# Rebalancing the last round of pass 1 between transposed and pre-laid row groups, and weaving the load order of the final two rounds

A Trainium2 kernel in raw Bass, reviewed for correctness before it was run.

## The reference

~~~python
import numpy as np
import jax
import jax.numpy as jnp
def _softmax(x, axis=-1):
    return jax.nn.softmax(x, axis=axis)
def _gelu(x):
    return jax.nn.gelu(x, approximate=True)
def _silu(x):
    return jax.nn.silu(x)
def _sigmoid(x):
    return jax.nn.sigmoid(x)
def _layernorm(x, axis=-1, eps=1e-05):
    m = jnp.mean(x, axis=axis, keepdims=True)
    v = jnp.var(x, axis=axis, keepdims=True)
    return (x - m) / jnp.sqrt(v + eps)
def _scatter_add(tgt, idx, src, axis=0):
    return tgt.at[idx].add(src)
def _segment_sum(src, seg, n):
    return jax.ops.segment_sum(src, seg, n)
kernel_name = 'mk_adj_resnorm_d2_adj_r2_3c1c17'
def setup_inputs(seed: int=0):
    np.random.seed(seed)
    _w = jnp.asarray
    def _rec_inputs():
        import jax
        import jax.numpy as jnp
        _gk = jax.random.key(seed)
        x = 0.0001732 + 1 * jax.random.normal(jax.random.fold_in(_gk, 1), (5120, 64), jnp.float32)
        _a = jax.random.bernoulli(jax.random.fold_in(_gk, 2), 0.000390625, (5120, 5120))
        _af = _a.astype(jnp.float32)
        _af = _af * jax.random.uniform(jax.random.fold_in(_gk, 3), (5120, 5120), jnp.float32, 0.05, 0.02)
        adj = _af
        return (x, adj)
    x, adj = _rec_inputs()
    def _L0_gnn_setup():
        import jax, jax.numpy as jnp
        import numpy as np
        N_USERS = 2048
        N_ITEMS = 3072
        EMB = 64
        LN_EPS = 1e-05
        key = jax.random.key(seed)
        ks = jax.random.split(key, 10)
        N = N_USERS + N_ITEMS
        ego = jax.random.normal(ks[0], (N, EMB), jnp.float32)
        adj = (jax.random.uniform(ks[1], (N, N), jnp.float32) < 0.01).astype(jnp.float32) * 0.02
        xav = float(np.sqrt(6.0 / (EMB + EMB)))
        W_u = jax.random.uniform(ks[2], (EMB, EMB), jnp.float32, -xav, xav)
        W_i = jax.random.uniform(ks[3], (EMB, EMB), jnp.float32, -xav, xav)
        diag_u = jax.random.uniform(ks[4], (N_USERS,), jnp.float32, 0.99, 1.01)
        diag_i = jax.random.uniform(ks[5], (N_ITEMS,), jnp.float32, 0.99, 1.01)
        par_u = jax.random.uniform(ks[6], (2,), jnp.float32, 0.0, 0.99)
        par_i = jax.random.uniform(ks[7], (2,), jnp.float32, 0.0, 0.99)
        ln_gamma = jnp.ones((EMB,), jnp.float32)
        ln_beta = jnp.zeros((EMB,), jnp.float32)
        return {'ego_embeddings': ego, 'adj': adj, 'W_u': W_u, 'diag_u': diag_u, 'par_u': par_u, 'W_i': W_i, 'diag_i': diag_i, 'par_i': par_i, 'ln_gamma': ln_gamma, 'ln_beta': ln_beta}
    _L0_gnn_all = _L0_gnn_setup()
    _L0_gnn_in = {k: v for k, v in _L0_gnn_all.items() if k in ('W_u', 'diag_u', 'par_u', 'W_i', 'diag_i', 'par_i', 'ln_gamma', 'ln_beta')}
    del _L0_gnn_all
    def _L1_gnn_setup():
        import jax, jax.numpy as jnp
        import numpy as np
        N, D, H = (8192, 64, 128)
        GAIN = 0.2
        key = jax.random.key(seed)
        ks = jax.random.split(key, 6)
        X = jax.random.normal(ks[0], (N, D), dtype=jnp.float32)
        t = jax.random.uniform(ks[1], (1,), dtype=jnp.float32)
        Wt = jax.random.uniform(ks[2], (N, N), dtype=jnp.float32)
        B = GAIN * jnp.eye(D, dtype=jnp.float32) + 0.01 * jax.random.normal(ks[3], (D, D), dtype=jnp.float32)
        W1 = jax.random.normal(ks[4], (D + 1, H), dtype=jnp.float32) * (1.0 / np.sqrt(D + 1))
        b1 = jnp.zeros((H,), dtype=jnp.float32)
        W2 = jax.random.normal(ks[5], (H, D), dtype=jnp.float32) * (1.0 / np.sqrt(H))
        b2 = jnp.zeros((D,), dtype=jnp.float32)
        return {'X': X, 't': t, 'Wt': Wt, 'B': B, 'W1': W1, 'b1': b1, 'W2': W2, 'b2': b2}
    _L1_gnn_all = _L1_gnn_setup()
    _L1_gnn_in = {k: v for k, v in _L1_gnn_all.items() if k in ('t', 'B', 'W1', 'b1', 'W2', 'b2')}
    del _L1_gnn_all
    return {'x': x, 'adj': adj, 'L0_gnn_W_u': _L0_gnn_in['W_u'], 'L0_gnn_diag_u': _L0_gnn_in['diag_u'], 'L0_gnn_par_u': _L0_gnn_in['par_u'], 'L0_gnn_W_i': _L0_gnn_in['W_i'], 'L0_gnn_diag_i': _L0_gnn_in['diag_i'], 'L0_gnn_par_i': _L0_gnn_in['par_i'], 'L0_gnn_ln_gamma': _L0_gnn_in['ln_gamma'], 'L0_gnn_ln_beta': _L0_gnn_in['ln_beta'], 'L1_gnn_t': _L1_gnn_in['t'], 'L1_gnn_B': _L1_gnn_in['B'], 'L1_gnn_W1': _L1_gnn_in['W1'], 'L1_gnn_b1': _L1_gnn_in['b1'], 'L1_gnn_W2': _L1_gnn_in['W2'], 'L1_gnn_b2': _L1_gnn_in['b2']}
def reference(x, adj, L0_gnn_W_u, L0_gnn_diag_u, L0_gnn_par_u, L0_gnn_W_i, L0_gnn_diag_i, L0_gnn_par_i, L0_gnn_ln_gamma, L0_gnn_ln_beta, L1_gnn_t, L1_gnn_B, L1_gnn_W1, L1_gnn_b1, L1_gnn_W2, L1_gnn_b2):
    import jax
    import jax.numpy as jnp
    def _L0_gnn_ref(ego_embeddings, adj, W_u, diag_u, par_u, W_i, diag_i, par_i, ln_gamma, ln_beta):
        import jax, jax.numpy as jnp
        import numpy as np
        N_USERS = 2048
        N_ITEMS = 3072
        EMB = 64
        LN_EPS = 1e-05
        nu = diag_u.shape[0]
        res = ego_embeddings
        ego_u = ego_embeddings[:nu]
        ego_i = ego_embeddings[nu:]
        u = par_u[0] * par_u[1] * (diag_u[:, None] * ego_u @ W_u) + ego_u
        i = par_i[0] * par_i[1] * (diag_i[:, None] * ego_i @ W_i) + ego_i
        e = jnp.concatenate([u, i], axis=0)
        h = adj @ (adj.T @ e)
        mu = jnp.mean(h, axis=-1, keepdims=True)
        var = jnp.var(h, axis=-1, keepdims=True)
        out = (h - mu) * jax.lax.rsqrt(var + LN_EPS) * ln_gamma + ln_beta + res
        return out
    def _L1_gnn_ref(X, t, Wt, B, W1, b1, W2, b2):
        import jax, jax.numpy as jnp
        import numpy as np
        N, D, H = (8192, 64, 128)
        GAIN = 0.2
        n = X.shape[0]
        tcol = jnp.broadcast_to(t.reshape(1, 1), (n, 1))
        h = jnp.tanh(jnp.concatenate([X, tcol], axis=1) @ W1 + b1)
        u_intra = h @ W2 + b2
        XB = X @ B.T
        u_comm = Wt @ XB - jnp.sum(Wt, axis=1, keepdims=True) * XB
        return u_intra + u_comm
    x = _layernorm(x + _L0_gnn_ref(x, adj, L0_gnn_W_u, L0_gnn_diag_u, L0_gnn_par_u, L0_gnn_W_i, L0_gnn_diag_i, L0_gnn_par_i, L0_gnn_ln_gamma, L0_gnn_ln_beta), axis=-1)
    x = _layernorm(x + _L1_gnn_ref(x, L1_gnn_t, adj, L1_gnn_B, L1_gnn_W1, L1_gnn_b1, L1_gnn_W2, L1_gnn_b2), axis=-1)
    return x
_drawn_inputs = setup_inputs
def setup_inputs(seed=0):
    import zlib
    import numpy as np
    out = dict(_drawn_inputs(seed))
    spreads = {'L0_gnn_ln_gamma': (1.0, 0.2),
     'L0_gnn_ln_beta': (0.0, 0.1),
     'L1_gnn_b1': (0.0, 0.1),
     'L1_gnn_b2': (0.0, 0.1)}
    factors = {'L0_gnn_diag_u': 8.0, 'L0_gnn_W_i': 6.973, 'L0_gnn_diag_i': 8.0, 'L1_gnn_B': 2.731}
    for name, (base, spread) in spreads.items():
        noise = np.random.default_rng([zlib.crc32(name.encode()), seed]).standard_normal(out[name].shape)
        drawn = base * np.exp(spread * noise) if base else spread * noise
        out[name] = jnp.asarray(drawn.astype(out[name].dtype))
    for name, factor in factors.items():
        out[name] = (out[name] * factor).astype(out[name].dtype)
    return out
~~~

## The kernel before

This version passed the check below.

~~~python
from contextlib import ExitStack
import concourse.bass as bass
from concourse import mybir
F32 = mybir.dt.float32
BF16 = mybir.dt.bfloat16
ALU = mybir.AluOpType
ACT = mybir.ActivationFunctionType
AX = mybir.AxisListType
P = 128
D = 64
N = 5120
HALVES = 2
CHUNKS = 5
TILES = 4
BANK = TILES * P
ROWS8 = TILES * HALVES
HIDDEN = 128
N_USERS = 2048
USER_CHUNKS = N_USERS // BANK
PANELS = CHUNKS * TILES
SLOTS = TILES
GROUPS = CHUNKS * TILES
PIECE = HALVES * HALVES * BANK
PANEL = CHUNKS * PIECE
STAGES = 2
GROUP = HALVES * HALVES * P
BUFFERS = 4
ROUNDS = PANELS // SLOTS
EPS = 1e-5
CHUNK_ORDER = [CHUNKS - 1] + list(range(CHUNKS - 1))
BATCHES = [(CHUNKS - 1, 0, 1), (CHUNKS - 1, 1, TILES)] + [(c, 0, TILES) for c in range(CHUNKS - 1)]
NORMS = 2 * len(BATCHES)
def spread(count, parts):
    return [count * (n + 1) // parts - count * n // parts for n in range(parts)]
class Plan:
    def __init__(self, loaded_pairs):
        self.loaded_pairs = loaded_pairs
        self.loaded = [(c, t + i) for c, t in loaded_pairs for i in range(2)]
        self.turned = [(c, t) for c in range(CHUNKS) for t in range(TILES) if (c, t) not in self.loaded]
        self.pairs = len(loaded_pairs)
        self.segments = len(self.turned) // 2 or CHUNKS
        self.loaded_in = spread(len(self.loaded), self.segments)
        self.second_in = spread(CHUNKS * HALVES - 2, self.segments)
        self.sums_in = spread(self.pairs, self.segments)
    def order_of_use(self):
        order, i = [], 0
        for segment, count in enumerate(self.loaded_in):
            used = [("piece", c) for c, _ in self.turned[2 * segment:2 * segment + 2]]
            used += [("pair", (i + n) // 2) for n in range(count)]
            i += count
            order += [item for item in dict.fromkeys(used) if item not in order]
        return order + [("piece", c) for c in range(CHUNKS) if ("piece", c) not in order]
    def order_of_release(self):
        order, i, part = [], 0, 0
        for second, loaded in zip(self.second_in, self.loaded_in):
            order += [("piece", CHUNK_ORDER[n // HALVES]) for n in range(part, part + second) if n % HALVES]
            order += [("pair", n // 2) for n in range(i, i + loaded) if n % 2]
            part += second
            i += loaded
        return order + [("piece", c) for c in CHUNK_ORDER if ("piece", c) not in order]
REGULAR = Plan([(1, 0), (1, 2), (3, 0), (3, 2), (4, 2)])
LAST = Plan([(c, t) for c in range(CHUNKS) for t in (0, 2)])
def plan_of(k):
    return LAST if isinstance(k, int) and k == ROUNDS - 1 else REGULAR
def gnn_kernel(nc, adj, adj_rows, x, matrices, columns, lines, out):
    with ExitStack() as ctx:
        def sb(name, shape, dt=F32):
            return ctx.enter_context(nc.sbuf_tensor(name, shape, dt))
        def sem(name):
            return ctx.enter_context(nc.semaphore(name))
        ring = sb("ring", [P, SLOTS * PANEL])
        xrow = sb("xrow", [P, CHUNKS * BANK])
        e_ht = sb("e_ht", [P, CHUNKS * BANK])
        scratch = sb("scratch", [P, BUFFERS * 2 * GROUP + STAGES * GROUP])
        sums_part = sb("sums_part", [P, PANELS * GROUPS * HALVES])
        rowsum = sb("rowsum", [P, GROUPS * HALVES])
        ident = sb("ident", [P, P])
        stacked = sb("stacked", [P, D])
        columns_sb = sb("columns_sb", [P, columns.shape[1]])
        lines_sb = sb("lines_sb", [P, lines.shape[0]])
        par_prod = sb("par_prod", [P, 2])
        scale = sb("scale", [P, GROUPS * HALVES])
        b1_t = sb("b1_t", [P, 1])
        eps_sb = sb("eps_sb", [P, 1])
        table_warm = sb("table_warm", [P, 2])
        yt_sb = sb("yt_sb", [P, HALVES * P])
        y_sb = sb("y_sb", [P, HALVES * D])
        acc = ctx.enter_context(nc.psum_tensor("acc", [P, CHUNKS, BANK], F32))
        bank_a = ctx.enter_context(nc.psum_tensor("bank_a", [P, BANK], F32))
        bank_v = ctx.enter_context(nc.psum_tensor("bank_v", [P, BANK], F32))
        bank_y = ctx.enter_context(nc.psum_tensor("bank_y", [P, BANK], F32))
        def piece(slot, c, f, h):
            at = slot * PANEL + c * PIECE + (f * HALVES + h) * BANK
            return ring[:, at:at + BANK]
        stage_at = BUFFERS * 2 * GROUP
        matrices_sb = scratch[:, stage_at:stage_at + 2 * P]
        w_ui = matrices_sb[:, 0:P]
        w_ii = matrices_sb[:, P:2 * P]
        widths = [P, HIDDEN, D, GROUPS * HALVES, 1, 1, 1]
        ends = [sum(widths[:n + 1]) for n in range(len(widths))]
        bb, w1_sb, w2_sb, diag_sb, w1_t, b1_sb, b2_sb = (columns_sb[:, e - w:e] for w, e in zip(widths, ends))
        gamma_sb = lines_sb[:, 0:D]
        beta_sb = lines_sb[:, D:2 * D]
        par_sb = lines_sb[:, 2 * D:2 * D + 4]
        t_sb = lines_sb[:, 2 * D + 4:2 * D + 5]
        zeros = scratch[:, stage_at + 2 * P:stage_at + 2 * P + BANK // 2].bitcast(BF16)
        xb = scratch[:, 0:CHUNKS * BANK]
        work = scratch[:, CHUNKS * BANK:(CHUNKS + 1) * BANK]
        th = scratch[:, (CHUNKS + 1) * BANK:(CHUNKS + 2) * BANK]
        xb_stage = scratch[:, (CHUNKS + 2) * BANK:(CHUNKS + 2) * BANK + SLOTS * HALVES * D]
        norm_at = (CHUNKS + 2) * BANK + SLOTS * HALVES * D
        def norm_part(n, first, width):
            at = norm_at + (n % 2) * ROWS8 * 10 + first * ROWS8
            return scratch[:, at:at + width * ROWS8]
        def stats(n):
            return norm_part(n, 0, 6)
        def moments(n):
            return norm_part(n, 6, 2)
        def deviation(n):
            return norm_part(n, 8, 1)
        def inverse(n):
            return norm_part(n, 9, 1)
        xt = ring[:, 3 * PANEL:3 * PANEL + CHUNKS * BANK]
        def chunk(tile, c):
            return tile[:, c * BANK:(c + 1) * BANK]
        def rows(ap):
            return ap.rearrange("p (k d) -> p k d", d=D)
        def e_tile(c, t, h):
            at = c * BANK + (t * HALVES + h) * D
            return e_ht[:, at:at + D]
        def turned(r, h):
            at = stage_at + (r % STAGES) * GROUP + h * HALVES * P
            return scratch[:, at:at + HALVES * P]
        def turn_bank(r, h):
            return (bank_v if r % 2 else bank_a)[:, h * HALVES * P:(h + 1) * HALVES * P]
        def buffer(k, u, m):
            return (u * plan_of(k).pairs + m) % BUFFERS
        def uses(k, u, m):
            return k * (SLOTS * REGULAR.pairs // BUFFERS) + ((u * plan_of(k).pairs + m) // BUFFERS + 1)
        def loaded_pair(k, u, m):
            at = buffer(k, u, m) * 2 * GROUP
            return scratch[:, at:at + 2 * GROUP]
        def loaded(k, u, i, h):
            at = (i % 2) * GROUP + h * HALVES * P
            return loaded_pair(k, u, i // 2)[:, at:at + HALVES * P]
        def sum_column(c, t, h):
            return (c * TILES + t) * HALVES + h
        def tanh_part(n):
            return (work if n % 2 else th)[:, :]
        yt_ps = bank_y[:, 0:HALVES * P]
        y_ps = bank_y[:, HALVES * P:HALVES * P + HALVES * D]
        x_loaded = sem("x_loaded")
        small_loaded = sem("small_loaded")
        landed = [[sem(f"landed_{s}_{c}") for c in range(CHUNKS)] for s in range(SLOTS)]
        rows_landed = [sem(f"rows_landed_{m}") for m in range(BUFFERS)]
        rows_used = sem("rows_used")
        rows_summed = sem("rows_summed")
        ident_ready = sem("ident_ready")
        zeros_ready = sem("zeros_ready")
        scale_step = sem("scale_step")
        x_turned = sem("x_turned")
        xt_copied = sem("xt_copied")
        xw_ready = sem("xw_ready")
        xw_scaled = sem("xw_scaled")
        e_ready = sem("e_ready")
        x2_step = sem("x2_step")
        act_turned = sem("act_turned")
        dve_turned = sem("dve_turned")
        act_copied = sem("act_copied")
        dve_copied = sem("dve_copied")
        first_done = sem("first_done")
        yt_copied = sem("yt_copied")
        y_summed = sem("y_summed")
        y_copied = sem("y_copied")
        second_done = sem("second_done")
        rowsum_ready = sem("rowsum_ready")
        ht_copied = sem("ht_copied")
        h_turned = sem("h_turned")
        stats_ready = sem("stats_ready")
        moments_ready = sem("moments_ready")
        deviation_ready = sem("deviation_ready")
        inverse_ready = sem("inverse_ready")
        centred = sem("centred")
        normed = sem("normed")
        gamma_step = sem("gamma_step")
        x1_turned = sem("x1_turned")
        x1t_copied = sem("x1t_copied")
        xb_ready = sem("xb_ready")
        xb_copied = sem("xb_copied")
        xb_staged = sem("xb_staged")
        third_done = sem("third_done")
        hidden_ready = sem("hidden_ready")
        tanh_ready = sem("tanh_ready")
        mlp_done = sem("mlp_done")
        scaled_xb = sem("scaled_xb")
        base_ready = sem("base_ready")
        ut_copied = sem("ut_copied")
        u_turned = sem("u_turned")
        z_ready = sem("z_ready")
        z_centred = sem("z_centred")
        z_normed = sem("z_normed")
        stored = sem("stored")
        block = ctx.enter_context(nc.Block())
        @block.sync
        def _(sp):
            sp.dma_start(xrow[:, :], x).then_inc(x_loaded, 16)
            sp.dma_start(matrices_sb[:, :], matrices).then_inc(small_loaded, 16)
            sp.dma_start(columns_sb[:, :], columns).then_inc(small_loaded, 16)
            sp.dma_start(lines_sb[:, :], lines.partition_broadcast(P)).then_inc(small_loaded, 16)
            def load(panel, slot, c):
                at = slot * PANEL + c * PIECE
                sp.dma_start(ring[:, at:at + PIECE], adj[bass.ds((panel * CHUNKS + c) * P, P), :]
                             ).then_inc(landed[slot][c], 16)
            def load_rows(k, u, m):
                pair = k * (SLOTS * REGULAR.pairs) + (u * plan_of(k).pairs + m)
                if not isinstance(pair, int) or pair >= BUFFERS:
                    sp.wait_ge(rows_used, pair + (1 - BUFFERS))
                    sp.wait_ge(rows_summed, pair + (1 - BUFFERS))
                sp.dma_start(loaded_pair(k, u, m), adj_rows[bass.ds(pair * P, P), :]
                             ).then_inc(rows_landed[buffer(k, u, m)], 16)
            for u in range(3):
                for kind, n in REGULAR.order_of_use():
                    if kind == "piece":
                        load(u, u, n)
                    else:
                        load_rows(0, u, n)
            for c in range(CHUNKS):
                load(3, 3, c)
            def round_of_loads(k):
                for slot in range(SLOTS):
                    before = (k, slot - 1) if slot > 0 else (k - 1, SLOTS - 1)
                    for kind, n in plan_of(before[0]).order_of_release():
                        if kind == "piece":
                            sp.wait_ge(second_done, k * (SLOTS * CHUNKS)
                                       + ((slot - SLOTS) * CHUNKS + CHUNK_ORDER.index(n) + 1))
                            load(k * SLOTS + slot, slot, n)
                        else:
                            load_rows(*before, n)
            with sp.Fori(1, ROUNDS - 1) as k:
                round_of_loads(k)
            round_of_loads(ROUNDS - 1)
            for m in range(LAST.pairs):
                load_rows(ROUNDS - 1, SLOTS - 1, m)
            with sp.Fori(0, CHUNKS - 1) as k:
                for slot in range(SLOTS):
                    for c in range(CHUNKS):
                        sp.wait_ge(third_done, k * (SLOTS * CHUNKS) + (slot * CHUNKS + c + 1))
                        load(k * SLOTS + slot, slot, c)
            for c in range(CHUNKS):
                if c < CHUNKS - 1:
                    sp.wait_ge(z_normed, c + 1)
                else:
                    sp.wait_ge(normed, NORMS + 1)
                sp.dma_start(out[:, c * BANK:(c + 1) * BANK], chunk(xrow, c)).then_inc(stored, 16)
            sp.wait_ge(stored, 16 * CHUNKS)
        @block.gpsimd
        def _(pool):
            nc.gpsimd.memset(ident[:, :], 0.0).then_inc(ident_ready, 1)
            pool.wait_ge(ident_ready, 1)
            nc.gpsimd.affine_select(out=ident[:, :], in_=ident[:, :], compare_op=ALU.not_equal, fill=1.0,
                                    base=0, pattern=[[-1, P]], channel_multiplier=1).then_inc(ident_ready, 1)
            pool.wait_ge(ident_ready, 2)
            nc.gpsimd.tensor_tensor(stacked[:, :], ident[:, 0:D], ident[:, D:P], ALU.add).then_inc(ident_ready, 1)
            pool.wait_ge(e_ready, CHUNKS)
            nc.gpsimd.tensor_tensor(xrow[:, :], xrow[:, :], xrow[:, :], ALU.add).then_inc(x2_step, 1)
            pool.wait_ge(x2_step, 1)
            tiles = GROUPS * HALVES
            nc.gpsimd.tensor_tensor(rows(xrow[:, :]), rows(xrow[:, :]),
                                    beta_sb[:, :].unsqueeze(1).to_broadcast([P, tiles, D]),
                                    ALU.add).then_inc(x2_step, 1)
            pool.wait_ge(x2_step, 2)
            with pool.Fori(1, CHUNKS - 1) as k:
                for slot in range(SLOTS):
                    pool.wait_ge(third_done, k * (SLOTS * CHUNKS) + (slot + 1) * CHUNKS)
                    pool.wait_ge(xb_copied, k + 3)
                    nc.gpsimd.tensor_copy(
                        xb_stage[:, slot * HALVES * D:(slot + 1) * HALVES * D],
                        xb[:, bass.ds(k * BANK + slot * HALVES * D, HALVES * D)]).then_inc(xb_staged, 1)
            pool.wait_ge(rowsum_ready, 1)
            pool.wait_ge(x1_turned, len(BATCHES))
            pool.wait_ge(xb_staged, SLOTS * (CHUNKS - 2))
            for c in range(CHUNKS):
                nc.gpsimd.tensor_tensor(
                    rows(chunk(xb, c)), rows(chunk(xb, c)),
                    rowsum[:, c * ROWS8:(c + 1) * ROWS8].unsqueeze(2).to_broadcast([P, ROWS8, D]),
                    ALU.mult).then_inc(scaled_xb, 1)
                pool.wait_ge(scaled_xb, c + 1)
                nc.gpsimd.tensor_tensor(chunk(xrow, c), chunk(xrow, c), chunk(xb, c),
                                        ALU.subtract).then_inc(base_ready, 1)
            for c in range(CHUNKS - 1):
                n = NORMS + c
                pool.wait_ge(moments_ready, n + 1)
                nc.gpsimd.tensor_tensor(rows(chunk(xrow, c)), rows(chunk(xrow, c)),
                                        moments(n)[:, 0:2 * ROWS8:2].unsqueeze(2).to_broadcast([P, ROWS8, D]),
                                        ALU.subtract).then_inc(z_centred, 1)
                pool.wait_ge(z_centred, c + 1)
                pool.wait_ge(inverse_ready, n + 1)
                nc.gpsimd.tensor_tensor(rows(chunk(xrow, c)), rows(chunk(xrow, c)),
                                        inverse(n).unsqueeze(2).to_broadcast([P, ROWS8, D]),
                                        ALU.mult).then_inc(z_normed, 1)
        @block.scalar
        def _(act):
            act.wait_ge(zeros_ready, 1)
            nc.scalar.activation(table_warm[:, 0:1], eps_sb[:, 0:1], ACT.Sqrt)
            for c in range(CHUNKS):
                act.wait_ge(x_turned, c + 1)
                nc.scalar.copy(chunk(xt, c), acc[:, c, :]).then_inc(xt_copied, 1)
            with act.Fori(0, PANELS - SLOTS) as n:
                for r in range(0, len(REGULAR.turned), 2):
                    act.wait_ge(act_turned, n * REGULAR.segments + (r // 2 + 1))
                    for h in range(HALVES):
                        last = nc.scalar.activation(
                            turned(r, h), turn_bank(r, h), ACT.Copy,
                            accum_out=sums_part[:, bass.ds(n * (GROUPS * HALVES) + sum_column(*REGULAR.turned[r], h), 1)])
                    last.then_inc(act_copied, 1)
            def copy_ht(q):
                act.wait_ge(second_done, (PANELS - 1) * CHUNKS + q + 1)
                nc.scalar.copy(chunk(e_ht, CHUNK_ORDER[q]), acc[:, CHUNK_ORDER[q], :]).then_inc(ht_copied, 1)
            def square_root(n, tiles):
                act.wait_ge(moments_ready, n + 1)
                nc.scalar.activation(deviation(n)[:, 0:tiles], moments(n)[:, 1:2 * tiles:2], ACT.Sqrt,
                                     bias=eps_sb[:, 0:1]).then_inc(deviation_ready, 1)
            for b, (c, t0, t1) in enumerate(BATCHES):
                tiles = (t1 - t0) * HALVES
                if b == 0:
                    copy_ht(0)
                    copy_ht(1)
                    square_root(0, tiles)
                    copy_ht(2)
                    square_root(1, tiles)
                    copy_ht(3)
                    copy_ht(4)
                else:
                    square_root(2 * b, tiles)
                    square_root(2 * b + 1, tiles)
                act.wait_ge(x1_turned, b + 1)
                nc.scalar.copy(chunk(e_ht, c)[:, t0 * P:t1 * P], bank_v[:, t0 * P:t1 * P]).then_inc(x1t_copied, 1)
                act.wait_ge(xb_ready, b + 1)
                nc.scalar.copy(chunk(xb, c)[:, t0 * P:t1 * P], bank_y[:, t0 * P:t1 * P]).then_inc(xb_copied, 1)
            for n in range(CHUNKS * HALVES):
                act.wait_ge(hidden_ready, n + 1)
                if n >= 2:
                    act.wait_ge(mlp_done, n - 1)
                nc.scalar.activation(tanh_part(n),
                                     (bank_y if n % 2 else bank_v)[:, :], ACT.Tanh,
                                     bias=b1_t[:, 0:1]).then_inc(tanh_ready, 1)
            nc.scalar.activation(table_warm[:, 1:2], eps_sb[:, 0:1], ACT.Sqrt)
            for c in range(CHUNKS):
                act.wait_ge(third_done, (PANELS - 1) * CHUNKS + c + 1)
                nc.scalar.activation(chunk(e_ht, c), acc[:, c, :], ACT.Identity,
                                     bias=b2_sb[:, 0:1]).then_inc(ut_copied, 1)
                if c > 0:
                    square_root(NORMS + c - 1, ROWS8)
            square_root(NORMS + CHUNKS - 1, ROWS8)
        @block.vector
        def _(dve):
            nc.vector.memset(zeros[:, :], 0.0)
            nc.vector.memset(eps_sb[:, :], EPS).then_inc(zeros_ready, 1)
            dve.wait_ge(small_loaded, 3 * 16)
            nc.vector.tensor_tensor(par_prod[:, 0:2], par_sb[:, 0:4:2], par_sb[:, 1:4:2],
                                    ALU.mult).then_inc(scale_step, 1)
            dve.wait_ge(scale_step, 1)
            nc.vector.tensor_scalar(scale[:, :], diag_sb[:, :], par_prod[:, 1:2], None,
                                    ALU.mult).then_inc(scale_step, 1)
            dve.wait_ge(scale_step, 2)
            users = USER_CHUNKS * ROWS8
            nc.vector.tensor_scalar(scale[:, 0:users:HALVES], diag_sb[:, 0:users:HALVES], par_prod[:, 0:1], None,
                                    ALU.mult).then_inc(scale_step, 1)
            nc.vector.scalar_tensor_tensor(out=b1_t[:, :], in0=w1_t[:, :], scalar=t_sb[:, 0:1], in1=b1_sb[:, :],
                                           op0=ALU.mult, op1=ALU.add).then_inc(scale_step, 1)
            dve.wait_ge(scale_step, 4)
            dve.wait_ge(x_loaded, 16)
            for c in range(CHUNKS):
                dve.wait_ge(xw_ready, c + 1)
                nc.vector.tensor_tensor(
                    rows(chunk(e_ht, c)), rows(acc[:, c, :]),
                    scale[:, c * ROWS8:(c + 1) * ROWS8].unsqueeze(2).to_broadcast([P, ROWS8, D]),
                    ALU.mult).then_inc(xw_scaled, 1)
                dve.wait_ge(xw_scaled, c + 1)
                nc.vector.tensor_tensor(chunk(e_ht, c), chunk(e_ht, c), chunk(xrow, c),
                                        ALU.add).then_inc(e_ready, 1)
            def panel_sums(k, u, c, t, h, count):
                at = u * GROUPS * HALVES + sum_column(c, t, h)
                return sums_part[:, bass.ds(k * (SLOTS * GROUPS * HALVES) + at, count)]
            def round_of_sums(k):
                plan = plan_of(k)
                for u in range(SLOTS):
                    m = 0
                    for segment in range(plan.segments):
                        for _ in range(plan.sums_in[segment]):
                            dve.wait_ge(rows_landed[buffer(k, u, m)], 16 * uses(k, u, m))
                            nc.vector.tensor_reduce(
                                panel_sums(k, u, *plan.loaded_pairs[m], 0, 2 * HALVES),
                                loaded_pair(k, u, m).rearrange("p (k j) -> p k j", j=HALVES * P),
                                AX.X, ALU.add).then_inc(rows_summed, 1)
                            m += 1
                        r = 2 * segment + 1
                        if r < len(plan.turned):
                            dve.wait_ge(dve_turned, k * (SLOTS * plan.segments) + (u * plan.segments + segment + 1))
                            for h in range(HALVES):
                                last = nc.vector.tensor_scalar(
                                    turned(r, h), turn_bank(r, h), 1.0, None, ALU.mult, ALU.add,
                                    accum_out=panel_sums(k, u, *plan.turned[r], h, 1))
                            last.then_inc(dve_copied, 1)
                    if plan.turned:
                        dve.wait_ge(first_done, k * SLOTS + (u + 1))
                    else:
                        dve.wait_ge(rows_used, k * (SLOTS * REGULAR.pairs) + (u + 1) * plan.pairs)
                    nc.vector.tensor_copy(yt_sb[:, :], yt_ps).then_inc(yt_copied, 1)
                    dve.wait_ge(y_summed, k * SLOTS + (u + 1))
                    nc.vector.tensor_copy(y_sb[:, :], y_ps).then_inc(y_copied, 1)
            with dve.Fori(0, ROUNDS - 1) as k:
                round_of_sums(k)
            round_of_sums(ROUNDS - 1)
            def inverse_deviations(src, n, tiles):
                for k in range(tiles):
                    last = nc.vector.bn_stats(stats(n)[:, k * 6:(k + 1) * 6], src[:, k * D:(k + 1) * D])
                last.then_inc(stats_ready, 1)
                dve.wait_ge(stats_ready, n + 1)
                for k in range(tiles):
                    last = nc.vector.bn_aggr(moments(n)[:, k * 2:(k + 1) * 2], stats(n)[:, k * 6:(k + 1) * 6])
                last.then_inc(moments_ready, 1)
                dve.wait_ge(deviation_ready, n + 1)
                nc.vector.reciprocal(inverse(n)[:, 0:tiles], deviation(n)[:, 0:tiles]).then_inc(inverse_ready, 1)
            def normalise(dst, src, n, tiles):
                at = min(n, NORMS) + 1
                dve.wait_ge(moments_ready, n + 1)
                nc.vector.tensor_tensor(rows(dst), rows(src),
                                        moments(n)[:, 0:2 * tiles:2].unsqueeze(2).to_broadcast([P, tiles, D]),
                                        ALU.subtract).then_inc(centred, 1)
                dve.wait_ge(centred, at)
                dve.wait_ge(inverse_ready, n + 1)
                nc.vector.tensor_tensor(rows(dst), rows(dst),
                                        inverse(n)[:, 0:tiles].unsqueeze(2).to_broadcast([P, tiles, D]),
                                        ALU.mult).then_inc(normed, 1)
                dve.wait_ge(normed, at)
            dve.wait_ge(x2_step, 2)
            for b, (c, t0, t1) in enumerate(BATCHES):
                tiles = (t1 - t0) * HALVES
                h_rows, z, x_rows = (a[:, t0 * P:t1 * P] for a in (bank_a, work, chunk(xrow, c)))
                dve.wait_ge(h_turned, max(b, 1))
                inverse_deviations(h_rows, 2 * b, tiles)
                normalise(z, h_rows, 2 * b, tiles)
                nc.vector.tensor_tensor(rows(z), rows(z), gamma_sb[:, :].unsqueeze(1).to_broadcast([P, tiles, D]),
                                        ALU.mult).then_inc(gamma_step, 1)
                dve.wait_ge(gamma_step, 2 * b + 1)
                nc.vector.tensor_tensor(z, z, x_rows, ALU.add).then_inc(gamma_step, 1)
                dve.wait_ge(gamma_step, 2 * b + 2)
                inverse_deviations(z, 2 * b + 1, tiles)
                normalise(x_rows, z, 2 * b + 1, tiles)
            dve.wait_ge(act_copied, (PANELS - SLOTS) * REGULAR.segments)
            nc.vector.tensor_reduce(rowsum[:, :], sums_part[:, :].rearrange("p (n k) -> p k n", n=PANELS),
                                    AX.X, ALU.add).then_inc(rowsum_ready, 1)
            for c in range(CHUNKS):
                dve.wait_ge(u_turned, c + 1)
                dve.wait_ge(base_ready, c + 1)
                nc.vector.tensor_tensor(chunk(xrow, c), (bank_a, bank_v, bank_y)[c % 3][:, :], chunk(xrow, c),
                                        ALU.add).then_inc(z_ready, 1)
                dve.wait_ge(z_ready, c + 1)
                if c >= 2:
                    dve.wait_ge(z_normed, c - 1)
                inverse_deviations(chunk(xrow, c), NORMS + c, ROWS8)
            normalise(chunk(xrow, CHUNKS - 1), chunk(xrow, CHUNKS - 1), NORMS + CHUNKS - 1, ROWS8)
        @block.tensor
        def _(pe):
            def turn_chunk(bank, tile, c, done, t0=0, t1=TILES):
                for t in range(t0, t1):
                    at = c * BANK + t * P
                    last = pe.transpose(bank[:, t * P:(t + 1) * P], tile[:, at:at + P], ident[:, :])
                last.then_inc(done, 1)
            def times_blocks(bank, tile_t, c, blocks, done, t0=0, t1=TILES):
                for t in range(t0, t1):
                    at = c * BANK + t * P
                    last = pe.matmul(bank[:, t * P:(t + 1) * P], tile_t[:, at:at + P], blocks[:, :],
                                     start=True, stop=True)
                last.then_inc(done, 1)
            pe.wait_ge(x_loaded, 16)
            pe.wait_ge(ident_ready, 3)
            for c in range(CHUNKS):
                turn_chunk(acc[:, c, :], xrow, c, x_turned)
            pe.wait_ge(small_loaded, 3 * 16)
            pe.wait_ge(zeros_ready, 1)
            for c in range(CHUNKS):
                pe.wait_ge(xt_copied, c + 1)
                times_blocks(acc[:, c, :], xt, c, w_ui if c < USER_CHUNKS else w_ii, xw_ready)
            for c in range(CHUNKS):
                pe.wait_ge(xw_scaled, c + 1)
                last = pe.matmul(acc[:, c, :], zeros[:, 0:P], zeros[:, :], start=True, stop=False,
                                 skip_group_check=True)
            pe.wait_ge(e_ready, CHUNKS)
            def turn_group(k, u, r):
                c, t = plan_of(k).turned[r]
                if c not in {before for before, _ in plan_of(k).turned[:r]}:
                    pe.wait_ge(landed[u][c], k * 16 + 16)
                for h in range(HALVES):
                    for f in range(HALVES):
                        last = pe.transpose(turn_bank(r, h)[:, f * P:(f + 1) * P],
                                            piece(u, c, f, h)[:, t * P:(t + 1) * P], ident[:, :])
                last.then_inc(dve_turned if r % 2 else act_turned, 1)
            def first_product(group, rows_of, start=False, stop=False):
                for h in range(HALVES):
                    last = pe.matmul(yt_ps[h * D:(h + 1) * D, :], e_tile(*group, h), rows_of(h),
                                     start=start, stop=stop)
                return last
            def first_turned(k, u, r):
                plan = plan_of(k)
                pe.wait_ge(dve_copied if r % 2 else act_copied,
                           k * (SLOTS * plan.segments) + (u * plan.segments + r // 2 + 1))
                return first_product(plan.turned[r], lambda h: turned(r, h), stop=(r == len(plan.turned) - 1))
            def first_loaded(k, u, i):
                plan = plan_of(k)
                if i % 2 == 0:
                    pe.wait_ge(rows_landed[buffer(k, u, i // 2)], 16 * uses(k, u, i // 2))
                last = first_product(plan.loaded[i], lambda h: loaded(k, u, i, h), start=(i == 0),
                                     stop=(not plan.turned and i == len(plan.loaded) - 1))
                if i % 2 == 1:
                    last.then_inc(rows_used, 1)
                return last
            def second_product(k, u, part):
                c, f = CHUNK_ORDER[part // HALVES], part % HALVES
                if part == 0:
                    pe.wait_ge(y_copied, k * SLOTS + (u + 1))
                if f == 0 and c not in {turned for turned, _ in plan_of(k).turned}:
                    pe.wait_ge(landed[u][c], k * 16 + 16)
                for h in range(HALVES):
                    last = pe.matmul(acc[h * D:(h + 1) * D, c, :], y_sb[:, f * D:(f + 1) * D], piece(u, c, f, h),
                                     start=False, stop=False, skip_group_check=True)
                if f == HALVES - 1:
                    last.then_inc(second_done, 1)
            def sum_y(k, u):
                pe.wait_ge(yt_copied, k * SLOTS + (u + 1))
                for f in range(HALVES):
                    last = pe.matmul(y_ps[:, f * D:(f + 1) * D], yt_sb[:, f * P:(f + 1) * P], stacked[:, :],
                                     start=True, stop=True)
                last.then_inc(y_summed, 1)
            def round_of_pass_1(k):
                plan = plan_of(k)
                for u in range(SLOTS):
                    part = i = 0
                    for segment in range(plan.segments):
                        groups = range(len(plan.turned))[2 * segment:2 * segment + 2]
                        for r in groups:
                            turn_group(k, u, r)
                        for _ in range(plan.second_in[segment] if u > 0 else 0):
                            second_product(k, u - 1, part)
                            part += 1
                        for _ in range(plan.loaded_in[segment]):
                            last = first_loaded(k, u, i)
                            i += 1
                        for r in groups:
                            last = first_turned(k, u, r)
                    if plan.turned:
                        last.then_inc(first_done, 1)
                    while u > 0 and part < CHUNKS * HALVES:
                        second_product(k, u - 1, part)
                        part += 1
                    sum_y(k, u)
            with pe.Fori(0, CHUNKS - 1) as k:
                round_of_pass_1(k)
                for part in range(CHUNKS * HALVES):
                    second_product(k, SLOTS - 1, part)
            round_of_pass_1(CHUNKS - 1)
            for part in range(CHUNKS * HALVES):
                second_product(CHUNKS - 1, SLOTS - 1, part)
                if part == 2 * HALVES - 1:
                    pe.wait_ge(ht_copied, 1)
                    turn_chunk(bank_a, e_ht, CHUNK_ORDER[0], h_turned)
            def third_product(u, weights, c, first=False):
                for f in range(HALVES):
                    for h in range(HALVES):
                        last = pe.matmul(acc[h * D:(h + 1) * D, c, :], weights[:, f * D:(f + 1) * D],
                                         piece(u, c, f, h), start=(first and f == 0), stop=False,
                                         skip_group_check=True)
                last.then_inc(third_done, 1)
            def xb_of(c, u):
                at = c * BANK + u * HALVES * D
                return xb[:, at:at + HALVES * D]
            def third_of_panel(k, u, weights, then=None):
                for c in range(CHUNKS):
                    pe.wait_ge(landed[u][c], k * 16 + 16 * (CHUNKS + 1))
                    third_product(u, weights, c)
                    if then:
                        then(c)
            for b, (c, t0, t1) in enumerate(BATCHES):
                pe.wait_ge(normed, 2 * b + 2)
                if b > 0:
                    pe.wait_ge(x1t_copied, b)
                turn_chunk(bank_v, xrow, c, x1_turned, t0, t1)
                if 0 < b < CHUNKS:
                    pe.wait_ge(ht_copied, b + 1)
                    turn_chunk(bank_a, e_ht, CHUNK_ORDER[b], h_turned)
                pe.wait_ge(x1t_copied, b + 1)
                if b > 0:
                    pe.wait_ge(xb_copied, b)
                times_blocks(bank_y, e_ht, c, bb, xb_ready, t0, t1)
                if b < SLOTS:
                    if b == 0:
                        pe.wait_ge(ht_copied, CHUNKS)
                    pe.wait_ge(xb_copied, min(b + 1, 2))
                    weights = xb_of(CHUNK_ORDER[0], b)
                    for to in range(CHUNKS):
                        third_product(b, weights, to, first=(b == 0))
                else:
                    third_of_panel(0, b - SLOTS, xb_of(0, b - SLOTS))
            def hidden(n):
                c, h = divmod(n, HALVES)
                if n >= 2:
                    pe.wait_ge(tanh_ready, n - 1)
                elif n == 1:
                    pe.wait_ge(xb_copied, len(BATCHES))
                pe.matmul((bank_y if n % 2 else bank_v)[:, :], w1_sb[h * D:(h + 1) * D, :],
                          e_ht[h * D:(h + 1) * D, c * BANK:(c + 1) * BANK],
                          start=True, stop=True).then_inc(hidden_ready, 1)
            def mlp(units):
                hidden(units[0])
                for n in units:
                    c, h = divmod(n, HALVES)
                    if n < units[-1]:
                        hidden(n + 1)
                    pe.wait_ge(tanh_ready, n + 1)
                    pe.matmul(acc[h * D:(h + 1) * D, c, :], w2_sb, tanh_part(n),
                              start=False, stop=False, skip_group_check=True).then_inc(mlp_done, 1)
            for u in range(2, SLOTS):
                mlp(range((u - 2) * CHUNKS, (u - 1) * CHUNKS))
                third_of_panel(0, u, xb_of(0, u))
            def turn_u(c):
                pe.wait_ge(ut_copied, c + 1)
                if c >= 3:
                    pe.wait_ge(z_ready, c - 2)
                turn_chunk((bank_a, bank_v, bank_y)[c % 3], e_ht, c, u_turned)
            def staged(k, u):
                pe.wait_ge(xb_staged, k * SLOTS + (u + 1 - SLOTS))
                return xb_stage[:, u * HALVES * D:(u + 1) * HALVES * D]
            with pe.Fori(1, CHUNKS - 2) as k:
                for u in range(SLOTS):
                    third_of_panel(k, u, staged(k, u))
            k = CHUNKS - 2
            for u in range(SLOTS):
                third_of_panel(k, u, staged(k, u), then=turn_u if u == SLOTS - 1 else None)
def kernel(x, adj, L0_gnn_W_u, L0_gnn_diag_u, L0_gnn_par_u, L0_gnn_W_i, L0_gnn_diag_i, L0_gnn_par_i,
           L0_gnn_ln_gamma, L0_gnn_ln_beta, L1_gnn_t, L1_gnn_B, L1_gnn_W1, L1_gnn_b1, L1_gnn_W2, L1_gnn_b2):
    import numpy as np
    import concourse.bacc as bacc
    from concourse.bass_utils import run_bass_kernel_spmd
    nc = bacc.Bacc("TRN2", target_bir_lowering=False, num_devices=1)
    def blocks(a, b):
        m = np.zeros((P, P), np.float32)
        m[0:D, 0:D], m[D:P, D:P] = a, b
        return m
    def rows_of(panels, plan):
        pairs = by_pair[panels][:, [c * 2 + t // 2 for c, t in plan.loaded_pairs]]
        return pairs.reshape(-1, 2 * GROUP)
    w1 = np.asarray(L1_gnn_W1)
    by_pair = (np.asarray(adj).reshape(HALVES, CHUNKS, 2, 2, P, HALVES, PANELS, P)
               .transpose(6, 1, 2, 4, 3, 0, 5, 7).reshape(PANELS, CHUNKS * 2, P, 2 * GROUP))
    a6 = np.asarray(adj).reshape(HALVES, CHUNKS, BANK, HALVES, CHUNKS, TILES, P)
    laid = {
        "adj": a6.transpose(4, 5, 1, 6, 3, 0, 2).reshape(PANELS * CHUNKS * P, PIECE),
        "adj_rows": np.concatenate([rows_of(panels, plan) for panels, plan in (
            (slice(0, PANELS - SLOTS), REGULAR), (slice(PANELS - SLOTS, PANELS), LAST))]),
        "x": np.asarray(x).reshape(HALVES, CHUNKS, TILES, P, D).transpose(3, 1, 2, 0, 4).reshape(P, CHUNKS * BANK),
        "matrices": np.concatenate([blocks(L0_gnn_W_u, L0_gnn_W_i), blocks(L0_gnn_W_i, L0_gnn_W_i)], axis=1),
        "columns": np.concatenate([
            blocks(np.asarray(L1_gnn_B).T, np.asarray(L1_gnn_B).T), np.tile(w1[0:D], (HALVES, 1)), L1_gnn_W2,
            np.concatenate([L0_gnn_diag_u, L0_gnn_diag_i]).reshape(HALVES, CHUNKS, TILES, P)
            .transpose(3, 1, 2, 0).reshape(P, GROUPS * HALVES),
            w1[D].reshape(P, 1), np.asarray(L1_gnn_b1).reshape(P, 1),
            np.tile(np.asarray(L1_gnn_b2).reshape(D, 1), (HALVES, 1))], axis=1),
        "lines": np.concatenate([L0_gnn_ln_gamma, L0_gnn_ln_beta, L0_gnn_par_u, L0_gnn_par_i, L1_gnn_t]),
    }
    arrays, args = {}, {}
    for name, a in laid.items():
        a = np.ascontiguousarray(a)
        arrays["in_" + name] = a
        args[name] = nc.dram_tensor("in_" + name, a.shape, mybir.dt.from_np(a.dtype), kind="ExternalInput").ap()
    args["out"] = nc.dram_tensor("out_rows", (P, CHUNKS * BANK), F32, kind="ExternalOutput").ap()
    gnn_kernel(nc, **args)
    r = run_bass_kernel_spmd(nc, [arrays], core_ids=[0])
    got = r.results[0]["out_rows"].reshape(P, CHUNKS, TILES, HALVES, D).transpose(3, 1, 2, 0, 4)
    return np.ascontiguousarray(got.reshape(N, D))
~~~

## The change

In the last round every group of the adjacency used to arrive a second time in row layout, which cost DMA traffic. The change drops three of the ten row pairs per panel from `LAST`, so that six groups per panel are again transposed on the TensorEngine. On the sync queue the last `LATE` rounds are unrolled. Their ring pieces and row pairs are merged by a sort key, with `SPREAD` setting how far the pieces run ahead of the pairs, so that both streams stay fed to the end of the pass.

~~~diff
--- before.py
+++ after.py
@@ -25,8 +25,10 @@
 STAGES = 2
 GROUP = HALVES * HALVES * P
 BUFFERS = 4
 ROUNDS = PANELS // SLOTS
+LATE = 2
+SPREAD = 0.8
 EPS = 1e-5
 CHUNK_ORDER = [CHUNKS - 1] + list(range(CHUNKS - 1))
 BATCHES = [(CHUNKS - 1, 0, 1), (CHUNKS - 1, 1, TILES)] + [(c, 0, TILES) for c in range(CHUNKS - 1)]
 NORMS = 2 * len(BATCHES)
@@ -58,9 +60,9 @@
             part += second
             i += loaded
         return order + [("piece", c) for c in CHUNK_ORDER if ("piece", c) not in order]
 REGULAR = Plan([(1, 0), (1, 2), (3, 0), (3, 2), (4, 2)])
-LAST = Plan([(c, t) for c in range(CHUNKS) for t in (0, 2)])
+LAST = Plan([(c, t) for c in range(CHUNKS) for t in (0, 2)][3:])
 def plan_of(k):
     return LAST if isinstance(k, int) and k == ROUNDS - 1 else REGULAR
 def gnn_kernel(nc, adj, adj_rows, x, matrices, columns, lines, out):
     with ExitStack() as ctx:
@@ -225,23 +227,28 @@
                     else:
                         load_rows(0, u, n)
             for c in range(CHUNKS):
                 load(3, 3, c)
-            def round_of_loads(k):
+            def load_again(k, slot, n):
+                sp.wait_ge(second_done, k * (SLOTS * CHUNKS)
+                           + ((slot - SLOTS) * CHUNKS + CHUNK_ORDER.index(n) + 1))
+                load(k * SLOTS + slot, slot, n)
+            with sp.Fori(1, ROUNDS - LATE) as k:
                 for slot in range(SLOTS):
                     before = (k, slot - 1) if slot > 0 else (k - 1, SLOTS - 1)
-                    for kind, n in plan_of(before[0]).order_of_release():
+                    for kind, n in REGULAR.order_of_release():
                         if kind == "piece":
-                            sp.wait_ge(second_done, k * (SLOTS * CHUNKS)
-                                       + ((slot - SLOTS) * CHUNKS + CHUNK_ORDER.index(n) + 1))
-                            load(k * SLOTS + slot, slot, n)
+                            load_again(k, slot, n)
                         else:
                             load_rows(*before, n)
-            with sp.Fori(1, ROUNDS - 1) as k:
-                round_of_loads(k)
-            round_of_loads(ROUNDS - 1)
-            for m in range(LAST.pairs):
-                load_rows(ROUNDS - 1, SLOTS - 1, m)
+            first = (ROUNDS - LATE) * SLOTS
+            pieces = [(*divmod(panel, SLOTS), c) for panel in range(first, PANELS) for c in CHUNK_ORDER]
+            pairs = [(*divmod(panel, SLOTS), m) for panel in range(first - 1, PANELS)
+                     for m in range(plan_of(panel // SLOTS).pairs)]
+            woven = [(SPREAD * (n + 1), load_again, piece) for n, piece in enumerate(pieces)]
+            woven += [(n + 1, load_rows, pair) for n, pair in enumerate(pairs)]
+            for _, load_one, what in sorted(woven, key=lambda load: load[0]):
+                load_one(*what)
             with sp.Fori(0, CHUNKS - 1) as k:
                 for slot in range(SLOTS):
                     for c in range(CHUNKS):
                         sp.wait_ge(third_done, k * (SLOTS * CHUNKS) + (slot * CHUNKS + c + 1))
~~~

## The check

The check is the build for the chip, then a run in the instruction-level simulator with its race detector on. The run must end, and the outputs must be finite and agree with the reference within bounds. The ways it can end:

A. it passes
B. a data race: two accesses to the same memory (SBUF, PSUM or DRAM) that nothing orders, a PSUM bank conflict among them
C. a semaphore race: a wait that different increments can meet, or an increment or clear that is not ordered with a wait and can change what the wait sees
D. deadlock or hang: instructions wait on each other for ever, whether the build finds the cycle, the simulator stops, or the run times out
E. NaN or inf turns up in an output or on the way
F. wrong values: finite, but they differ from the reference by more than the check allows
G. a read of memory that was never written or still holds another tile's data, or an access out of bounds
H. the build refuses the kernel: no space, an operand or instruction that the hardware rules do not allow, or a check of the builder such as low-precision accumulation
I. the chip stops the program with an error

## The review, before the run

**What `LAST` becomes.** The slice `[3:]` leaves 7 pairs, so 14 groups are loaded. Six are turned: (0,0), (0,1), (0,2), (0,3), (1,0), (1,1). `segments` falls from 5 to 3, with `loaded_in` [4,5,5], `second_in` [2,3,3] and `sums_in` [2,2,3]. Before, `LAST.turned` was empty, so no turned path ran in round 4. Now it does, and its consumers need checking.

**Turn and copy semaphores in round 4 (least trusted).** DVE waits `dve_turned, k * (SLOTS * plan.segments) + (u * plan.segments + segment + 1)`. With k=4 and 3 segments the base is 48. Rounds 0 to 3 raised the semaphore 16 × 5 = 80 times, so the right base is 80. The waits run from 49 to 60 and are all met before the round starts.

- DVE's `tensor_scalar` on `turn_bank(1, h)` (`bank_v`) is therefore not ordered with PE's transposes in `turn_group(4, 0, 1)`.
- DVE's other waits here are `rows_landed` for pairs 80 and 81. SP issues those after `rows_used` and `rows_summed` reach 77 and 78, which belong to panel 15. They carry no edge from panel 16's transposes.
- PE's last edge from DVE is `y_copied` at 16, given before DVE enters round 4. PE's write of `bank_v` is unordered with DVE's read in either direction. The Trainium skill's PSUM page says such an overlap on one bank and quadrant is a collision that hardware does not arbitrate.
- `first_turned` uses the same base. PE waits `dve_copied` at 49 while it stands at 80, so its read of `turned(1, h)` is unordered with DVE's write.

**Even groups.** ACT runs `act.Fori(0, PANELS - SLOTS)`, 16 trips, all on `REGULAR`. Nothing copies r = 0, 2, 4 of panels 16 to 19. PE does not hang: `act_copied` stands at 80 and the largest threshold is 60. It multiplies stale stage-0 data left by panel 15. The 4 × 3 × 2 = 24 `sums_part` columns for those groups are never written, and the final `tensor_reduce` into `rowsum` reads them. That would be a read of memory that was never written, later, after the race.

**Woven loads.** There are 40 pieces with keys 0.8 to 32 and 53 pairs with keys 1 to 53.
- Pieces of panel 14 wait for panel 10's second product, which also interleaves panel 11's pairs; keys from 8.8 already have those five issued.
- Pieces of panel 18 wait on panel 14, interleaved with panel 15. At key 24.8 pairs through n=23 are out, and chunk position 0 needs only the first pair of panel 15.
- Pieces of panel 19 need panel 15's pairs, which end at n=24, before key 28.8.
- In the other direction, pair n needs pair 51+n used. For panel 12 (n=9), 12 pieces are out. For panel 16 (n=29), 37 are out. No cycle found.

**Row buffers.** `pair` = 80 + 7u + m, and 80 is a multiple of 4, so `buffer` and `uses` agree with the load order. Reuse waits on both `rows_used` and `rows_summed`. Safe.

**Ring pieces.** `load_again` waits on `second_done` for the same slot and chunk, after all PE reads of it. `landed` reaches 80 for round 4, which is what PE expects. Safe.

**`adj_rows` layout.** The host builds 80 + 28 = 108 pairs from the same `plan.loaded_pairs`. Indices stay in range.

**`first_done` and accumulation.** `first_done` is now raised in round 4, and DVE waits 17 to 20, which match. `start` falls on the first loaded group and `stop` on r=5. Safe.

**Build.** Names and shapes hold; integer k was already used for the last round. Nothing new in operand forms.

Forecast by chance: A 2%, B 84%, C 2%, D 2%, E 4%, F 2%, G 3%, H 1%, I 0%.

Forecast: B.

## The result

The version failed with a data race.

~~~text
PsumBankConflict: PSUM bank conflict (core 0): PE WRITE(bank_v) and the earlier DVE READ(bank_v) both use PSUM bank 6, partitions 0-31, and nothing orders them: the earlier instruction is DVE instruction #292 and engine PE is only synchronized with DVE instructions through #288. Two engines may not access one 2048-byte PSUM bank within the same 32-partition quadrant at the same time, reads included and whether or not their bytes overlap (here partitions 0-127 on DVE and 0-127 on PE): the bank is one single-ported RAM per partition and the hardware does not arbitrate. On trn2 the NEFF runs to completion and NRT reports TRAINIUM_NC_ERROR_TYPE_PSUM_COLLISION (NRT_EXEC_COMPLETED_WITH_ERR, code 1004), a colliding read can return corrupted data and a colliding Activation or DVE write is mostly dropped; measured for every pairing of a PE write, an Activation read or write and a DVE read or write in one block, clean across quadrants and across banks. Order the two with a semaphore wait, or put them on different banks. (neuron-cc's scheduler fences such pairs, in a pass concourse does not run; Tile serializes the accesses to each PSUM bank.)
Prior Instruction I-2023 : DVE TensorScalarPtr out=[dt.float32@scratch_set+4864:[[5120, 128], [1, 256]], dt.float32@sums_part_set+643:[[800, 128], [1, 1]]] in=[dt.float32@bank_v_set+256:[[512, 128], [1, 256]], 1] op0=AluOpType.mult reverse0=False op1=AluOpType.add reverse1=False apply_transpose=False is_tensor_scalar_addr=False is_scalar_tensor_tensor=False is_tensor_tensor_scan=False negate_second_output=False  update:S[dve_copied]++1
Current Instruction I-3198 :  PE Matmult out=[dt.float32@bank_v_set:[[512, 128], [1, 128]]] in=[dt.float32@ident_set:[[128, 128], [1, 128]], dt.float32@ring_set+128:[[40960, 128], [1, 128]]] start_tensor_calc=True stop_tensor_calc=True is_transpose=True tile_size=(128, 128) tile_position=(0, 0) 
~~~

## The repair

A later version passed the same check. Against the failing version:

~~~diff
--- before.py
+++ after.py
@@ -27,7 +27,7 @@
 BUFFERS = 4
 ROUNDS = PANELS // SLOTS
 LATE = 2
-SPREAD = 0.8
+SPREAD = .8
 EPS = 1e-5
 CHUNK_ORDER = [CHUNKS - 1] + list(range(CHUNKS - 1))
 BATCHES = [(CHUNKS - 1, 0, 1), (CHUNKS - 1, 1, TILES)] + [(c, 0, TILES) for c in range(CHUNKS - 1)]
@@ -312,14 +312,18 @@
             for c in range(CHUNKS):
                 act.wait_ge(x_turned, c + 1)
                 nc.scalar.copy(chunk(xt, c), acc[:, c, :]).then_inc(xt_copied, 1)
-            with act.Fori(0, PANELS - SLOTS) as n:
-                for r in range(0, len(REGULAR.turned), 2):
-                    act.wait_ge(act_turned, n * REGULAR.segments + (r // 2 + 1))
+            def copies(n, turned_before, plan):
+                for r in range(0, len(plan.turned), 2):
+                    act.wait_ge(act_turned, turned_before + (r // 2 + 1))
                     for h in range(HALVES):
                         last = nc.scalar.activation(
                             turned(r, h), turn_bank(r, h), ACT.Copy,
-                            accum_out=sums_part[:, bass.ds(n * (GROUPS * HALVES) + sum_column(*REGULAR.turned[r], h), 1)])
+                            accum_out=sums_part[:, bass.ds(n * (GROUPS * HALVES) + sum_column(*plan.turned[r], h), 1)])
                     last.then_inc(act_copied, 1)
+            with act.Fori(0, PANELS - SLOTS) as n:
+                copies(n, n * REGULAR.segments, REGULAR)
+            for u in range(SLOTS):
+                copies(PANELS - SLOTS + u, (PANELS - SLOTS) * REGULAR.segments + u * LAST.segments, LAST)
             def copy_ht(q):
                 act.wait_ge(second_done, (PANELS - 1) * CHUNKS + q + 1)
                 nc.scalar.copy(chunk(e_ht, CHUNK_ORDER[q]), acc[:, CHUNK_ORDER[q], :]).then_inc(ht_copied, 1)
@@ -403,16 +407,13 @@
                             m += 1
                         r = 2 * segment + 1
                         if r < len(plan.turned):
-                            dve.wait_ge(dve_turned, k * (SLOTS * plan.segments) + (u * plan.segments + segment + 1))
+                            dve.wait_ge(dve_turned, k * (SLOTS * REGULAR.segments) + (u * plan.segments + segment + 1))
                             for h in range(HALVES):
                                 last = nc.vector.tensor_scalar(
                                     turned(r, h), turn_bank(r, h), 1.0, None, ALU.mult, ALU.add,
                                     accum_out=panel_sums(k, u, *plan.turned[r], h, 1))
                             last.then_inc(dve_copied, 1)
-                    if plan.turned:
-                        dve.wait_ge(first_done, k * SLOTS + (u + 1))
-                    else:
-                        dve.wait_ge(rows_used, k * (SLOTS * REGULAR.pairs) + (u + 1) * plan.pairs)
+                    dve.wait_ge(first_done, k * SLOTS + (u + 1))
                     nc.vector.tensor_copy(yt_sb[:, :], yt_ps).then_inc(yt_copied, 1)
                     dve.wait_ge(y_summed, k * SLOTS + (u + 1))
                     nc.vector.tensor_copy(y_sb[:, :], y_ps).then_inc(y_copied, 1)
@@ -455,7 +456,7 @@
                 dve.wait_ge(gamma_step, 2 * b + 2)
                 inverse_deviations(z, 2 * b + 1, tiles)
                 normalise(x_rows, z, 2 * b + 1, tiles)
-            dve.wait_ge(act_copied, (PANELS - SLOTS) * REGULAR.segments)
+            dve.wait_ge(act_copied, (PANELS - SLOTS) * REGULAR.segments + SLOTS * LAST.segments)
             nc.vector.tensor_reduce(rowsum[:, :], sums_part[:, :].rearrange("p (n k) -> p k n", n=PANELS),
                                     AX.X, ALU.add).then_inc(rowsum_ready, 1)
             for c in range(CHUNKS):
@@ -512,7 +513,7 @@
             def first_turned(k, u, r):
                 plan = plan_of(k)
                 pe.wait_ge(dve_copied if r % 2 else act_copied,
-                           k * (SLOTS * plan.segments) + (u * plan.segments + r // 2 + 1))
+                           k * (SLOTS * REGULAR.segments) + (u * plan.segments + r // 2 + 1))
                 return first_product(plan.turned[r], lambda h: turned(r, h), stop=(r == len(plan.turned) - 1))
             def first_loaded(k, u, i):
                 plan = plan_of(k)
@@ -556,8 +557,7 @@
                             i += 1
                         for r in groups:
                             last = first_turned(k, u, r)
-                    if plan.turned:
-                        last.then_inc(first_done, 1)
+                    last.then_inc(first_done, 1)
                     while u > 0 and part < CHUNKS * HALVES:
                         second_product(k, u - 1, part)
                         part += 1
~~~

## Which parts matter

Each of these was run through the same check:

- the repair without its part at lines 30 to 30 (from `SPREAD = 0.8`) of the failing version: passed the check
- the repair without its part at lines 412 to 415 (from `if plan.turned:`) of the failing version: passed the check
- the repair without its part at lines 458 to 458 (from `dve.wait_ge(act_copied, (PANELS - SLOTS) * REGULAR.segments)`) of the failing version: passed the check
- only the part of the repair at lines 315 to 317 (from `with act.Fori(0, PANELS - SLOTS) as n:`) of the failing version: deadlocked ("DeadlockException: Deadlock detected! / simulate(): machine quiescent with 52 timeline(s) still parked — deadlock: /   core 0 I-1128: parked on SemWait { wait: SyncWait { sync_type: semaphore, id: 161, ant_name: Some("third_done"), wait_mode: sem_ge_reg, wait_value: None, wait_reg: Some("Pool_tmp_1124") }, receive_overhead_ns: 8 }")
- the repair without its part at lines 321 to 406 (from `accum_out=sums_part[:, bass.ds(n * (GROUPS * HALVES) + sum_column(*REG`) of the failing version: deadlocked ("DeadlockException: Deadlock detected! / simulate(): machine quiescent with 52 timeline(s) still parked — deadlock: /   core 0 I-1128: parked on SemWait { wait: SyncWait { sync_type: semaphore, id: 161, ant_name: Some("third_done"), wait_mode: sem_ge_reg, wait_value: None, wait_reg: Some("Pool_tmp_1124") }, receive_overhead_ns: 8 }")
- the repair without its part at lines 515 to 560 (from `k * (SLOTS * plan.segments) + (u * plan.segments + r // 2 + 1))`) of the failing version: failed with a data race ("RaceCondition: Single-core race (core 0) / READ(scratch) without proper synchronization with prior op WRITE(scratch) which is Activation instruction #167, but this READ is only synchronized with Activation instructions through #166. / Prior Instruction I-1319 : ACT Activation wait:S[act_turned]>=81 out=[dt.float32@scratch_set+4096:[[5120, 128], [1, 256]], dt.float32@sums_part_set+640:[[800, 128], [1, 1]]] in=[dt.float32@bank_a_set:[[512, 128], [1, 256]], 0, 1, 0] func=ActivationFunctionType.Copy ")

## Why

**The fault.** Slicing `LAST` with `[3:]` gives the last round six turned groups per panel, so its `segments` is 3. It was 5 before, through the fallback `len(self.turned) // 2 or CHUNKS`. DVE's wait in `round_of_sums` still takes its base from the current plan: `dve.wait_ge(dve_turned, k * (SLOTS * plan.segments) + (u * plan.segments + segment + 1))`. For k = 4 the base is 4 × 4 × 3 = 48. Rounds 0 to 3 ran on `REGULAR` and raised the semaphore 4 × 4 × 5 = 80 times. The first wait of the last round asks for 49 and is already met.

**The message, counted out.**
- DVE issues 16 instructions before the rounds. It then issues 17 per `REGULAR` panel: 5 row sums, 10 `tensor_scalar`, 2 copies. 16 + 16 × 17 = 288, so #288 is the copy that raises `y_copied` to 16.
- PE waits for that value before the second product of panel 15. It is PE's last ordering edge from DVE.
- In panel 16, #289 and #290 are the two row sums, and #291 and #292 are the `tensor_scalar` pair for r = 1.
- The printed output column 643 is 16 × 40 + 3, which is panel 16, group (0, 1), h = 1.
- The PE instruction reads `ring` at offset 128: slot 0, chunk 0, t = 1, f = 0, h = 0. It is the first transpose of `turn_group(4, 0, 1)`.

DVE therefore read `bank_v` before PE had begun to write that group there. The bank still held panel 15's last odd group.

**Two companions.**
- `first_turned` has the same base, so PE waits for `act_copied` and `dve_copied` from 49 while both can already stand at 80.
- ACT's loop `with act.Fori(0, PANELS - SLOTS) as n:` ends after panel 15. Nothing copies r = 0, 2, 4 of panels 16 to 19.

**What removes it.**
- In DVE's wait, `SLOTS * REGULAR.segments` makes the base 80. The first wait asks for 81, which only PE's transposes of panel 16 can supply. This orders the reported pair and is a cure, because DVE also reads the right data.
- The same base in `first_turned` is needed. Without that part the check reports PE's read of `scratch` against ACT #167. ACT issues 6 + 160 instructions through panel 15, so #167 is its first copy of panel 16.
- `copies` and its second call site give ACT the work for the last four panels.

**The two deadlocked runs.** Each defines `copies` and never calls it, because the calls sit in the part at lines 321 to 406. ACT then copies no turned group, and PE waits for `act_copied` in panel 0 for ever. `third_done`, on which the printed Pool wait is parked, comes after that in PE's code. These runs show that, once `copies` is a function, the call in the `act.Fori` loop is needed. They test neither the call for the last four panels nor DVE's threshold by itself, since both are bundled with that call.

**What has nothing to do with it.**
- `SPREAD = .8` is spelling.
- The `if plan.turned:` branches are always true once both plans have turned groups. The run that kept DVE's passed.
- Raising the `act_copied` wait before `rowsum` to 92 is redundant. DVE has already waited for `first_done`, which PE raises after its `act_copied` waits, and for `deviation_ready`, which ACT raises after its copies. The run without this part passed.
- The woven loads are unchanged in the repair, which passes.

**Not settled.** No run corrects only DVE's wait. By the code, `first_turned` would then still use stale stage data for the even groups, and 24 columns of `sums_part` would be summed unwritten (not run).

## On a chip

Yes. By the code alone, DVE's wait is already met, so it can copy panel 15's leftover transposes into `turned(1, h)` and into the row sums. Where its read overlaps PE's write in time, the Trainium skill's page "PSUM — Partial Sum Buffer" says the hardware does not arbitrate: the run ends with status 1004 and the colliding read mostly gets wrong data.

## The review in hindsight

The review forecast B and named the pair that the check reported: DVE's `tensor_scalar` on `bank_v` against the transposes of `turn_group(4, 0, 1)`. The deciding step was to set the base against the increments of the earlier rounds: "With k=4 and 3 segments the base is 48. Rounds 0 to 3 raised the semaphore 16 × 5 = 80 times".

It then asked whether any other wait ordered the two engines. Its answer, "PE's last edge from DVE is `y_copied` at 16", agrees with the tool's "only synchronized with DVE instructions through #288".

It also found the same base in `first_turned` and the missing ACT copies, and the repair changes both. Its remark that the final `tensor_reduce` would read unwritten `sums_part` columns later was not tested, since the race stopped the run first. No real flaw shows in the argument.

## What to carry to other kernels

When rounds of one loop follow different plans, the base of a cumulative semaphore threshold must be the sum of what the earlier rounds raised, not the round index times the current plan's count. A base that is too low does not by itself hang: the wait can be met too early, and what it guarded becomes a race unless something else orders it. When a plan that used to be empty on some path gains work there, check every engine that serves the path, including loops whose trip count leaves the special round out. Test such counts against the increments that have accumulated when the special round begins.
